# A change to a kernel

A Trainium2 kernel in raw Bass. Each change is traced through the code before it is run; then its result is given, and at the end why.

## The inputs

From the reference program:

~~~python
kernel_name = 'mk_decoder_postln_d1_seqx_r8_5469e0'
~~~

The reference program's inputs, by name, type and shape:

~~~text
x: float32 [16, 64, 512]
ctx_4096: float32 [16, 64, 512]
L0_attn_Wq: float32 [512, 512]
L0_attn_Wk: float32 [512, 128]
L0_attn_Wv: float32 [512, 128]
L0_attn_Wo: float32 [512, 512]
L0_xattn_Wq: float32 [512, 64]
L0_xattn_Wkv: float32 [1024, 64]
L0_xattn_Wout: float32 [64, 512]
L0_xattn_b_out: float32 [64]
L0_xattn_g: float32 [1, 64, 1]
L0_ffn_gate_w: float32 [16, 512]
L0_ffn_bias: float32 [16]
L0_ffn_Wg: float32 [16, 256, 512]
L0_ffn_Wu: float32 [16, 256, 512]
L0_ffn_Wd: float32 [16, 512, 256]
L0_ffn_Sg: float32 [256, 512]
L0_ffn_Su: float32 [256, 512]
L0_ffn_Sd: float32 [512, 256]
~~~

## The kernel

This version passes the check below. Parts that the changes do not touch are left out, as marked.

~~~python
from contextlib import ExitStack
import concourse.bass as bass
import concourse.mybir as mybir
import numpy as np
F32, F16, BF16 = mybir.dt.float32, mybir.dt.float16, mybir.dt.bfloat16
ALU = mybir.AluOpType
ACT = mybir.ActivationFunctionType
AX = mybir.AxisListType
B, S, H = 16, 64, 512
PAIRS = B // 2
HC = H // 128
NHQ, NHKV, D = 32, 8, 16
REP = NHQ // NHKV
NKV = NHKV * D
XH, XD = 8, 64
E, TOPK, I = 16, 4, 256
EPS = 1e-5
WS = 64.0
NEG = -1e30
WEXP = 2 * I * HC + H * I // 128
ZS = 16.0
def due(count):
    return not isinstance(count, int) or count > 0
def decoder_layer(nc, d):
    ctx = ExitStack()
    with ctx:
        def sb(name, shape, dt=F32):
            return ctx.enter_context(nc.sbuf_tensor(name, shape, dt))
        pairs_stack = ExitStack()
        def sb_pairs(name, shape, dt=F32):
            return pairs_stack.enter_context(nc.sbuf_tensor(name, shape, dt))
        def sem(name):
            return ctx.enter_context(nc.semaphore(name))
# ... lines 34 to 36 left out
        xres = sb("xres", [128, PAIRS, H])
# ... lines 38 to 42 left out
        before = sb("before", [128, E, E])
        rope = sb_pairs("rope", [128, 2, 16])
        kmask = sb_pairs("kmask", [128, NHKV])
        mask_q = sb_pairs("mask_q", [128, 128], BF16)
        mask_k = sb_pairs("mask_k", [128, NHKV, S], BF16)
# ... lines 48 to 50 left out
        wo = sb_pairs("wo", [128, REP, H])
        xwq_h = sb_pairs("xwq_h", [128, H], F16)
        xwq_l = sb_pairs("xwq_l", [128, H], F16)
        xwk_h = sb_pairs("xwk_h", [128, H], F16)
        xwk_l = sb_pairs("xwk_l", [128, H], F16)
# ... lines 56 to 63 left out
        gw_in = sb_pairs("gw_in", [128, HC, E])
        gw_h = sb_pairs("gw_h", [128, HC, E], F16)
        gw_l = sb_pairs("gw_l", [128, HC, E], F16)
        x_st = sb_pairs("x_st", [128, H])
        xt_st = sb_pairs("xt_st", [128, HC, 128])
        xt_h = sb_pairs("xt_h", [128, HC, 128], F16)
        xt_l = sb_pairs("xt_l", [128, HC, 128], F16)
# ... lines 71 to 80 left out
        o_t = sb_pairs("o_t", [128, REP, 2, S])
        y1 = sb_pairs("y1", [128, H])
# ... lines 83 to 86 left out
        ctx_st = sb_pairs("ctx_st", [128, H])
        ctxt_st = sb_pairs("ctxt_st", [128, 4, 128])
        cs = sb_pairs("cs", [128, 2, H], F16)
        xs = sb_pairs("xs", [128, 2, H], F16)
        kmx = sb_pairs("kmx", [128, 8])
        kng = sb_pairs("kng", [128, 8])
        ksum = sb_pairs("ksum", [128, 4, 2])
        krec = sb_pairs("krec", [128, 4, 2])
        k_e = sb_pairs("k_e", [128, 2, H])
        k_t = sb_pairs("k_t", [128, 2, 4, H])
        kx = sb_pairs("kx", [128, H])
# ... lines 98 to 103 left out
        mask_q_in = prob[:].rearrange("p b g m -> p (b g m)")[:, 0:128]
        mask_k_in = prob[:, 1, 0:NHKV, :]
        w_in = k_t[:].rearrange("p b t c -> p (b t c)")[:, 0:HC * 768].rearrange("p (c n) -> p c n", c=HC)
        xw_in = x_q[:].rearrange("p b t c -> p (b t c)")[:, 0:2 * H].rearrange("p (c n) -> p c n", c=2)
# ... lines 108 to 116 left out
        pa = ctx.enter_context(nc.psum_tensor("pa", [128, 1536], F32))
        pf = ctx.enter_context(nc.psum_tensor("pf", [128, 512], F32))
        pk = ctx.enter_context(nc.psum_tensor("pk", [128, 1024], F32))
        px = ctx.enter_context(nc.psum_tensor("px", [128, 1024], F32))
        pgu = pk[:].rearrange("p (i c) -> p i c", i=2)
        py = px[:].rearrange("p (i c) -> p i c", i=2)
        pzt = pf[:, 0:256]
        s_const, s_wraw = sem("s_const"), sem("s_wraw")
        s_setv, s_setp, s_seta = sem("s_setv"), sem("s_setp"), sem("s_seta")
        s_ld_xt, s_ld_x, s_ld_c, s_ld_ct = (sem(n) for n in ("s_ld_xt", "s_ld_x", "s_ld_c", "s_ld_ct"))
        s_xh, s_xl, s_qkv, s_rope, s_vbd = (sem(n) for n in ("s_xh", "s_xl", "s_qkv", "s_rope", "s_vbd"))
        s_qkt, s_qts, s_kbd, s_sc = (sem(n) for n in ("s_qkt", "s_qts", "s_kbd", "s_sc"))
        s_amax, s_asub, s_aexp, s_asum, s_arec = (sem(n) for n in ("s_amax", "s_asub", "s_aexp", "s_asum", "s_arec"))
        s_anorm, s_pt, s_pts, s_pv, s_ot, s_wo = (sem(n) for n in ("s_anorm", "s_pt", "s_pts", "s_pv", "s_ot", "s_wo"))
        s_ln1, s_rs1 = sem("s_ln1"), sem("s_rs1")
        s_ch, s_cl, s_x1h, s_x1l = (sem(n) for n in ("s_ch", "s_cl", "s_x1h", "s_x1l"))
        s_kmm, s_kmax, s_kneg, s_kexp, s_ktr, s_kts = (sem(n) for n in ("s_kmm", "s_kmax", "s_kneg", "s_kexp", "s_ktr", "s_kts"))
        s_kx, s_kxs, s_m, s_krec, s_mts = (sem(n) for n in ("s_kx", "s_kxs", "s_m", "s_krec", "s_mts"))
        s_qmm, s_qmax, s_qsub, s_qexp, s_qsum, s_qrec = (sem(n) for n in ("s_qmm", "s_qmax", "s_qsub", "s_qexp", "s_qsum", "s_qrec"))
        s_qnorm, s_qtr, s_xq = (sem(n) for n in ("s_qnorm", "s_qtr", "s_xq"))
        s_fin, s_oc, s_osq, s_var, s_vln, s_rst = (sem(n) for n in ("s_fin", "s_oc", "s_osq", "s_var", "s_vln", "s_rst"))
        s_ln2, s_rs2, s_x2st, s_x2t, s_xfh, s_xfl, s_gate, s_score = (
# ... lines 139 to 141 left out
        s_whi, s_wlo, s_route, s_gu, s_sg, s_z, s_zt, s_zh, s_zl, s_y, s_acc = (
# ... lines 143 to 156 stand in the diff
               ("gw", gw_in), ("gbias", gbias), ("before", before)]
        with nc.Block() as block:
            @block.sync
            def _(sp):
# ... lines 161 to 167 left out
                def load_k(j):
                    if due(2 * j):
                        sp.wait_ge(s_cl, 2 * j)
                    sp.dma_start(ctx_st[:], d["ctx"][bass.ds(j, 1)].rearrange("o p h -> (o p) h")).then_inc(s_ld_c, 16)
# ... lines 172 to 178 stand in the diff
                for name, tile in RAW[:1]:
                    sp.dma_start(tile[:], d[name]).then_inc(s_wraw, 16)
                load_a(0)
                for name, tile in CONSTS:
                    sp.dma_start(tile[:], d[name]).then_inc(s_const, 16)
# ... lines 184 to 195 stand in the diff
                    for lo, n in ((0, 512), (512, 256)):
                        for i, (x, w) in enumerate(parts):
                            for c in range(HC):
                                mm = pe.matmul(pa[:, lo:lo + n], x[:, c, :], w[:, c, lo:lo + n],
                                               start=(i == 0 and c == 0), stop=(i == 2 and c == HC - 1))
# ... lines 201 to 208 stand in the diff
                    pe.wait_ge(s_vbd, 4 * j + 4)
                    pe.transpose(pa[:, 768:896],
                                 qk_cos[:, :, :, :].rearrange("p a b c -> p (a b c)")[:, H:H + NKV], ident[:]).then_inc(s_qkt, 1)
                def scores(j, b):
# ... lines 213 to 217 left out
                    for rp in range(2):
                        out = pa[:, 512 * rp:512 * rp + 512]
                        pe.matmul(out, mask_q[:], mask_k[:].rearrange("p g m -> p (g m)"), start=True, stop=False)
# ... lines 221 to 234 stand in the diff
                            lo = PT_BANK[t] + 256 * g + 128 * rp
                            mm = pe.transpose(pa[:, lo:lo + 128],
                                              prob[:, b, 8 * rp + 2 * gp:8 * rp + 2 * gp + 2, :].rearrange("p g m -> p (g m)"),
                                              ident[:])
                    mm.then_inc(s_pt, 1)
                def weigh_values(j):
# ... lines 241 to 254 stand in the diff
                    qkv(j)
                    turn_qk(j)
                    scores(j, 0)
                    scores(j, 1)
                    for t in range(4):
                        turn_prob(j, t)
                    weigh_values(j)
# ... lines 262 to 269 stand in the diff
                    pe.matmul(pk[:, 0:512], xwk_l[:, 128 * dt:128 * dt + 128], cs[:, b, :], start=False,
                              stop=True).then_inc(s_kmm, 1)
                def k_turn(j, u):
# ... lines 273 to 303 stand in the diff
                    pe.matmul(px[:, 0:512], xs[:, b, 128 * nt:128 * nt + 128], xwq_l[:], start=False,
                              stop=True).then_inc(s_qmm, 1)
                def q_turn(j, u):
                    pe.wait_ge(s_qnorm, 8 * j + u + 1)
                    if due(8 * j + u):
                        pe.wait_ge(s_xq, 8 * j + u)
                    for t in range(4):
                        mm = pe.transpose(px[:, 512 + 128 * t:640 + 128 * t], q_e[:, u % 2, 128 * t:128 * t + 128], ident[:])
                    mm.then_inc(s_qtr, 1)
# ... lines 313 to 320 stand in the diff
                                           start=(t == 0), stop=(t == 3))
                    mm.then_inc(s_fin, 1)
                def variance(j):
                    pe.wait_ge(s_osq, j + 1)
                    pe.matmul(pf[:], onesbd[:], osq[:], start=True, stop=True).then_inc(s_var, 1)
                def turn_x2(j):
                    pe.wait_ge(s_ln2, 4 * j + 4)
                    pe.wait_ge(s_vln, j + 1)
                    for c in range(HC):
                        mm = pe.transpose(pf[:, 128 * c:128 * c + 128], x2_st[:, 128 * c:128 * c + 128], ident[:])
                    mm.then_inc(s_x2t, 1)
                def gate(j):
                    pe.wait_ge(s_xfl, j + 1)
                    pe.wait_ge(s_xfh, j + 1)
                    parts = [(xf_h, gw_h), (xf_h, gw_l), (xf_l, gw_h), (xf_l, gw_l)]
                    for i, (x, w) in enumerate(parts):
                        for c in range(HC):
# ... lines 338 to 388 stand in the diff
                        mm = pe.matmul(pf[64 * b:64 * b + 64, 64 * h:64 * h + 64], wv_in[:, h, :], wout_in[:, h, :],
                                       start=True, stop=True)
                mm.then_inc(s_setp, 1)
# ... lines 392 to 398 stand in the diff
                    act.wait_ge(s_ld_xt, 16 * (j + 1))
                    if due(j):
                        act.wait_ge(s_qkv, j)
                    act.activation(xt_h[:], xt_st[:], ACT.Copy).then_inc(s_xh, 1)
                def values(j):
# ... lines 404 to 411 left out
                def q_out(j):
                    act.wait_ge(s_qkt, j + 1)
                    if due(2 * j):
                        act.wait_ge(s_sc, 2 * j)
                    act.activation(q_t[:].rearrange("p b r q -> p r b q"),
                                   pa[:, 1024:1536].rearrange("p (r b q) -> p r b q", r=REP, b=2), ACT.Copy).then_inc(s_qts, 1)
# ... lines 418 to 424 stand in the diff
                    if t == 0:
# ... lines 426 to 429 left out
                def o_out(j):
                    act.wait_ge(s_pv, j + 1)
# ... lines 432 to 466 stand in the diff
                    act.wait_ge(s_ktr, 8 * j + u + 1)
# ... lines 468 to 470 left out
                    act.activation(k_t[:, b, :, 128 * dt:128 * dt + 128],
                                   pk[:, 512:1024].rearrange("p (t c) -> p t c", t=4), ACT.Copy).then_inc(s_kts, 1)
                def kx_out(j):
# ... lines 474 to 480 stand in the diff
                def q_tout(j, u):
                    b, nt = u // 4, u % 4
# ... lines 483 to 488 left out
                def centre(j):
                    act.wait_ge(s_fin, j + 1)
                    if due(4 * j - 3):
                        act.wait_ge(s_ln2, 4 * j - 3)
                    act.activation(oc[:], pf[:], ACT.Identity, bias=bc[:]).then_inc(s_oc, 1)
                    act.wait_ge(s_oc, j + 1)
                    act.activation(osq[:], oc[:], ACT.Square).then_inc(s_osq, 1)
                def root_o(j):
                    act.wait_ge(s_var, j + 1)
                    act.activation(ort[:], pf[:], ACT.Ln, bias=eps[:]).then_inc(s_vln, 1)
                    act.wait_ge(s_vln, j + 1)
                    act.activation(ort[:], ort[:], ACT.Exp, scale=-0.5).then_inc(s_rst, 1)
                def root2(j):
                    act.wait_ge(s_ln2, 4 * j + 3)
                    act.activation(ln2[:], mv2[:, 1:2], ACT.Ln, bias=eps[:]).then_inc(s_rs2, 1)
                    act.wait_ge(s_rs2, 2 * j + 1)
                    act.activation(rstd2[:], ln2[:], ACT.Exp, scale=-0.5).then_inc(s_rs2, 1)
                def x2t_hi(j):
                    act.wait_ge(s_x2t, j + 1)
                    act.activation(xf_h[:, bass.ds(j, 1)].rearrange("p o c t -> p (o c t)"), pf[:], ACT.Copy).then_inc(s_xfh, 1)
                def score_out(j):
                    act.wait_ge(s_gate, j + 1)
                    act.activation(score[:, bass.ds(j, 1), :].rearrange("p o e -> p (o e)"), pf[:, 0:E], ACT.Exp,
                                   scale=-1 / WS).then_inc(s_score, 1)
                def attention(j):
# ... lines 514 to 516 left out
                    a_exp(j, 0)
                    a_exp(j, 1)
# ... lines 519 to 594 stand in the diff
                        dve.wait_ge(s_qkt, j)
                    qk = pa[:, 0:H + NKV].rearrange("p (a b c) -> p a b c", b=2, c=8)
# ... lines 597 to 605 left out
                def key_blocks(j):
                    dve.wait_ge(s_qkt, j + 1)
                    if due(2 * j):
                        dve.wait_ge(s_sc, 2 * j)
                    dve.tensor_tensor(kbd[:],
                                      pa[:, 768:896].rearrange("p (b m) -> p b m", b=2).unsqueeze(2).to_broadcast([128, 2, NHKV, S]),
                                      kmask[:].unsqueeze(1).unsqueeze(3).to_broadcast([128, 2, NHKV, S]), ALU.mult).then_inc(s_kbd, 1)
# ... lines 613 to 621 left out
                def a_total(j, b):
# ... lines 623 to 625 left out
                    if due(2 * j - 1 + b):
                        dve.wait_ge(s_anorm, 2 * j - 1 + b)
                    dve.reciprocal(arec[:, b, :], asum[:, b, :]).then_inc(s_arec, 1)
# ... lines 629 to 635 stand in the diff
                    dve.memset(pause[:], 0.0)
                    dve.bn_aggr(mv1[:], st1[:]).then_inc(s_ln1, 1)
                def norm1(j):
# ... lines 639 to 666 stand in the diff
                    dve.tensor_reduce(qmx[:, u, :], q, AX.X, ALU.max).then_inc(s_qmax, 1)
# ... lines 668 to 672 left out
                def q_total(j, u):
# ... lines 674 to 680 left out
                def k_sums(j):
                    dve.wait_ge(s_kexp, 8 * j + 8)
                    if due(j):
                        dve.wait_ge(s_mts, j)
                    dve.reciprocal(krec[:], ksum[:]).then_inc(s_krec, 1)
                def m_out(j):
                    dve.wait_ge(s_m, j + 1)
                    dve.wait_ge(s_krec, j + 1)
# ... lines 689 to 695 stand in the diff
                    dve.wait_ge(s_rst, j + 1)
                    dve.scalar_tensor_tensor(y2[:], oc[:], xvec[:, 1:2], ort[:], ALU.mult, ALU.mult).then_inc(s_ln2, 1)
# ... lines 698 to 705 left out
                def norm2(j):
                    dve.wait_ge(s_rs2, 2 * j + 2)
                    if due(j):
                        dve.wait_ge(s_x2st, j)
                    dve.tensor_scalar(x2_st[:], y2[:], mv2[:, 0:1], rstd2[:], ALU.subtract, ALU.mult).then_inc(s_ln2, 1)
                def x2t_lo(j):
                    dve.wait_ge(s_xfh, j + 1)
# ... lines 713 to 719 stand in the diff
                        a_softmax(j, b)
                    for b in range(2):
# ... lines 722 to 773 stand in the diff
                dve.wait_ge(s_wraw, 16 * len(RAW))
# ... lines 775 to 782 stand in the diff
                dve.wait_ge(s_setv, 9)
                dve.scalar_tensor_tensor(bc[:], bmean[:], -1 / XD, xvec[:, 0:1], ALU.mult, ALU.add).then_inc(s_setv, 1)
                dve.tensor_scalar(pmean[:], pmean[:], 1 / XD, None, ALU.mult).then_inc(s_setv, 1)
                dve.wait_ge(s_setv, 11)
                for b in range(2):
# ... lines 788 to 796 stand in the diff
                    pool.wait_ge(s_arec, 2 * j + b + 1)
                    pool.tensor_tensor(prob[:, b], prob[:, b], arec[:, b, :].unsqueeze(2).to_broadcast([128, 16, S]),
                                       ALU.mult).then_inc(s_anorm, 1)
                def q_norm(j, u):
                    pool.wait_ge(s_qrec, 8 * j + u + 1)
                    q = q_e[:, u % 2, :].rearrange("p (h d) -> p h d", d=XD)
                    pool.tensor_tensor(q, q, qrec[:, u, :].unsqueeze(2).to_broadcast([128, XH, XD]),
                                       ALU.mult).then_inc(s_qnorm, 1)
                def keep_x2(j):
# ... lines 806 to 824 stand in the diff
        sg = sb("sg", [128, 2, I])
# ... lines 826 to 983 left out
    wo = i["L0_attn_Wo"].reshape(NHKV, REP, D, H).transpose(1, 0, 2, 3).reshape(REP, 128, H)
# ... lines 985 to 993 left out
    mask_k = np.where(q[None, :] > q[:, None], np.float32(NEG), np.float32(0))[:, None, :].repeat(NHKV, 1)
    mask_q = np.tile(np.eye(S, dtype=np.float32), (1, 2))
    mask_q, mask_k = (np.concatenate([m, np.zeros_like(m)], 0) for m in (mask_q, mask_k))
# ... lines 997 to 1026 left out
~~~

## The check

Each version is built for the chip and then run in the instruction-level simulator with its race detector on. The run must end, and the outputs must be finite and agree with the reference within bounds. A version can fail by a data race, a semaphore race, a deadlock, NaN or inf, wrong values, a read of memory that it has not written, or a refusal by the build. The simulator fills memory that was never written with NaN and refuses most reads of bytes that still belong to an earlier tile. The race detector takes semaphore waits and drains, with what follows from them, as order. Queue order serves between TensorE's matmuls and transposes, except in the row-tile case below; on another engine it does not order a compute instruction's write after an earlier compute instruction's read, whatever the distance. It also counts as data races, when nothing orders them, two engines on one PSUM bank and 32-partition quadrant, reads included; two matmuls from different row tiles of one tiling mode into one bank and quadrant; and two Pool instructions in which different Q7 cores both read or both write the same 16 partitions, the cores being counted from each operand's start partition. A wait on an engine's compute instruction covers its earlier compute instructions. Most reads of SBUF or PSUM bytes last written under another tensor's name are refused, padding included.

## Change 1, to the kernel above

~~~diff
--- before.py
+++ after.py
@@ -143,14 +143,19 @@
             sem(n) for n in ("s_whi", "s_wlo", "s_route", "s_gu", "s_sg", "s_z", "s_zt", "s_zh", "s_zl", "s_y", "s_acc"))
         s_stat3, s_rs3, s_norm3 = sem("s_stat3"), sem("s_rs3"), sem("s_norm3")
         SETA, SETV = 5, 15
-        def walk(eng, attention, iteration, end):
+        def walk(eng, attention, iteration):
             attention(0)
-            iteration(0, True, False)
-            iteration(1, True, True)
+            iteration(0, True, True, False)
+            iteration(1, True, True, True)
             with eng.Fori(2, PAIRS - 1) as j:
-                iteration(j, True, True)
-            iteration(PAIRS - 1, False, True)
-            end(PAIRS - 1)
+                iteration(j, True, True, True)
+            iteration(PAIRS - 1, False, True, True)
+            iteration(PAIRS, False, False, True)
+        def q_tile(j, u, lag):
+            v = u - 2 - lag
+            return (j, v) if v >= 0 else (j - 1, v + 8)
+        def q_runs(j, u, lag, keys, prev):
+            return keys if u - 2 - lag >= 0 else prev
         CONSTS = [("ident", ident), ("rope", rope), ("kmask", kmask), ("mask_q", mask_q_in), ("mask_k", mask_k_in),
                   ("onesbd", onesbd)]
         RAW = [("wqkv", w_in), ("wo", wo), ("xw", xw_in), ("wv", wv_in), ("wout", wout_in), ("xvec", xvec),
@@ -172,7 +177,7 @@
                     if due(j):
                         sp.wait_ge(s_kx, j)
                     sp.dma_start(ctxt_st[:], d["ctxt"][bass.ds(j, 1)].rearrange("o p c t -> (o p) c t")).then_inc(s_ld_ct, 16)
-                def iteration(j, attend, finish):
+                def iteration(j, attend, keys, prev):
                     if attend:
                         load_a(j + 1)
                         load_k(j + 1)
@@ -184,12 +189,14 @@
                 for name, tile in RAW[1:]:
                     sp.dma_start(tile[:], d[name]).then_inc(s_wraw, 16)
                 load_k(0)
-                walk(sp, lambda j: None, iteration, lambda j: None)
+                walk(sp, lambda j: None, iteration)
             @block.tensor
             def _(pe):
                 def qkv(j):
                     pe.wait_ge(s_xh, j + 1)
                     pe.wait_ge(s_xl, j + 1)
+                    if due(j):
+                        pe.wait_ge(s_ot, j)
                     if due(4 * j - 3):
                         pe.wait_ge(s_ln1, 4 * j - 3)
                     parts = [(xt_h, wqkv_h), (xt_h, wqkv_l), (xt_l, wqkv_h)]
@@ -201,8 +208,6 @@
                     mm.then_inc(s_qkv, 1)
                 def turn_qk(j):
                     pe.wait_ge(s_rope, 4 * j + 4)
-                    if due(j):
-                        pe.wait_ge(s_ot, j)
                     for r in range(REP):
                         pe.transpose(pa[:, 1024 + 128 * r:1152 + 128 * r],
                                      qk_cos[:, :, :, :].rearrange("p a b c -> p (a b c)")[:, 128 * r:128 * r + 128], ident[:])
@@ -221,14 +226,14 @@
                         mm = pe.matmul(out, q_t[:, b, 2 * rp:2 * rp + 2, :].rearrange("p r q -> p (r q)"),
                                        kbd[:, b].rearrange("p g m -> p (g m)"), start=False, stop=True)
                     mm.then_inc(s_sc, 1)
-                PT_BANK = [1024, 1024, 0, 512]
+                PT_BANK = [1024, 0, 512, 1024]
                 def turn_prob(j, t):
                     b, half = t // 2, t % 2
                     pe.wait_ge(s_anorm, 2 * j + b + 1)
                     if t == 1:
+                        pe.wait_ge(s_asub, 2 * j + 2)
+                    if t == 3:
                         pe.wait_ge(s_pts, 4 * j + 1)
-                    if t == 2:
-                        pe.wait_ge(s_asub, 2 * j + 2)
                     for g in range(2):
                         gp = 2 * half + g
                         for rp in range(2):
@@ -241,14 +246,14 @@
                     for b in range(2):
                         pe.wait_ge(s_pts, 4 * j + 2 * b + 2)
                         for gp in range(4):
-                            mm = pe.matmul(pa[32 * gp:32 * gp + 32, 1024 + 256 * b:1280 + 256 * b],
+                            mm = pe.matmul(pa[32 * gp:32 * gp + 32, 256 * b:256 * b + 256],
                                            vbd[:, b, gp].rearrange("p g d -> p (g d)"), prob_t[:, b, gp, :],
                                            start=True, stop=True)
                     mm.then_inc(s_pv, 1)
                 def out_proj(j):
                     pe.wait_ge(s_ot, j + 1)
                     for r in range(REP):
-                        mm = pe.matmul(pa[:, 0:512], o_t[:, r].rearrange("p b q -> p (b q)"), wo[:, r, :],
+                        mm = pe.matmul(pa[:, 512:1024], o_t[:, r].rearrange("p b q -> p (b q)"), wo[:, r, :],
                                        start=(r == 0), stop=(r == REP - 1))
                     mm.then_inc(s_wo, 1)
                 def attention(j):
@@ -262,8 +267,8 @@
                     out_proj(j)
                 def k_product(j, u):
                     b, dt = u // 4, u % 4
-                    if u == 0:
-                        pe.wait_ge(s_cl, 2 * j + 2)
+                    if dt == 0:
+                        pe.wait_ge(s_cl, 2 * j + b + 1)
                     if due(8 * j + u):
                         pe.wait_ge(s_kexp, 8 * j + u)
                     pe.matmul(pk[:, 0:512], xwk_h[:, 128 * dt:128 * dt + 128], cs[:, b, :], start=True, stop=False)
@@ -273,31 +278,30 @@
                     pe.wait_ge(s_kexp, 8 * j + u + 1)
                     if due(8 * j + u):
                         pe.wait_ge(s_kts, 8 * j + u)
-                    if u == 0:
-                        if due(j):
-                            pe.wait_ge(s_mts, j)
                     for t in range(4):
                         mm = pe.transpose(pk[:, 512 + 128 * t:640 + 128 * t], k_e[:, u % 2, 128 * t:128 * t + 128], ident[:])
                     mm.then_inc(s_ktr, 1)
                 def k_contract(j):
                     pe.wait_ge(s_kts, 8 * j + 8)
                     pe.wait_ge(s_ld_ct, 16 * (j + 1))
+                    if due(j):
+                        pe.wait_ge(s_score, j)
                     for t in range(4):
                         for b in range(2):
-                            mm = pe.matmul(pk[64 * b:64 * b + 64, 0:512], ctxt_st[:, t, 64 * b:64 * b + 64], k_t[:, b, t, :],
+                            mm = pe.matmul(pf[64 * b:64 * b + 64, :], ctxt_st[:, t, 64 * b:64 * b + 64], k_t[:, b, t, :],
                                            start=(t == 0), stop=(t == 3))
                     mm.then_inc(s_kx, 1)
                 def k_matrix(j):
                     pe.wait_ge(s_kxs, j + 1)
                     for h in range(XH):
                         p = 64 * (h % 2)
-                        mm = pe.matmul(pk[p:p + 64, 512 + 128 * (h // 2):640 + 128 * (h // 2)], kx[:, 64 * h:64 * h + 64],
+                        mm = pe.matmul(pf[p:p + 64, 128 * (h // 2):128 * (h // 2) + 128], kx[:, 64 * h:64 * h + 64],
                                        pbd[:, h].rearrange("p b o -> p (b o)"), start=True, stop=True)
                     mm.then_inc(s_m, 1)
                 def q_product(j, u):
                     b, nt = u // 4, u % 4
-                    if u == 0:
-                        pe.wait_ge(s_x1l, 2 * j + 2)
+                    if nt == 0:
+                        pe.wait_ge(s_x1l, 2 * j + b + 1)
                     if due(8 * j + u):
                         pe.wait_ge(s_qsub, 8 * j + u)
                     pe.matmul(px[:, 0:512], xs[:, b, 128 * nt:128 * nt + 128], xwq_h[:], start=True, stop=False)
@@ -313,8 +317,6 @@
                 def final(j):
                     pe.wait_ge(s_mts, j + 1)
                     pe.wait_ge(s_xq, 8 * j + 8)
-                    if due(j):
-                        pe.wait_ge(s_score, j)
                     for t in range(4):
                         for b in range(2):
                             mm = pe.matmul(pf[64 * b:64 * b + 64, :], m_t[:, t, b, :], x_q[:, b, t, :],
@@ -338,51 +340,52 @@
                             mm = pe.matmul(pf[:, 0:E], x[:, bass.ds(j, 1), c, :].rearrange("p o t -> p (o t)"), w[:, c, :],
                                            start=(i == 0 and c == 0), stop=(i == 3 and c == HC - 1))
                     mm.then_inc(s_gate, 1)
-                def end(j):
-                    final(j)
-                    variance(j)
-                    turn_x2(j)
-                    gate(j)
-                def iteration(j, attend, finish):
-                    k_product(j, 0)
-                    q_product(j, 0)
-                    if finish:
-                        final(j - 1)
-                    if attend:
-                        qkv(j + 1)
-                    k_turn(j, 0)
-                    k_product(j, 1)
-                    q_product(j, 1)
-                    if finish:
-                        variance(j - 1)
-                    if attend:
-                        turn_qk(j + 1)
-                    for u in range(2, 8):
-                        k_turn(j, u - 1)
-                        q_turn(j, u - 2)
-                        k_product(j, u)
-                        q_product(j, u)
+                def iteration(j, attend, keys, prev):
+                    for u in range(8):
+                        qj, qu = q_tile(j, u, 0)
+                        tj, tu = q_tile(j, u, 1)
+                        if keys:
+                            k_product(j, u)
+                        if q_runs(j, u, 0, keys, prev):
+                            q_product(qj, qu)
+                        if prev:
+                            if u == 0:
+                                k_contract(j - 1)
+                            if u == 3:
+                                final(j - 1)
+                            if u == 5:
+                                turn_x2(j - 1)
+                            if u == 6:
+                                gate(j - 1)
                         if attend:
+                            if u == 5:
+                                turn_prob(j + 1, 0)
+                                turn_prob(j + 1, 1)
+                            if u == 6:
+                                turn_prob(j + 1, 2)
+                                turn_prob(j + 1, 3)
+                            if u == 7:
+                                weigh_values(j + 1)
+                        if keys:
+                            k_turn(j, u)
+                        if q_runs(j, u, 1, keys, prev):
+                            q_turn(tj, tu)
+                        if prev:
+                            if u == 1:
+                                k_matrix(j - 1)
+                            if u == 3:
+                                variance(j - 1)
+                        if attend:
+                            if u == 0:
+                                qkv(j + 1)
+                            if u == 1:
+                                turn_qk(j + 1)
                             if u == 2:
                                 scores(j + 1, 0)
                             if u == 3:
                                 scores(j + 1, 1)
-                            if u >= 4:
-                                turn_prob(j + 1, u - 4)
-                        if finish:
-                            if u == 4:
-                                turn_x2(j - 1)
-                            if u == 6:
-                                gate(j - 1)
-                    k_turn(j, 7)
-                    q_turn(j, 6)
-                    if attend:
-                        weigh_values(j + 1)
-                    k_contract(j)
-                    q_turn(j, 7)
-                    if attend:
-                        out_proj(j + 1)
-                    k_matrix(j)
+                            if u == 7:
+                                out_proj(j + 1)
                 pe.wait_ge(s_wraw, 16 * len(RAW))
                 for h in range(XH):
                     for b in range(2):
@@ -392,7 +395,7 @@
                 pe.wait_ge(s_const, 16 * len(CONSTS))
                 pe.wait_ge(s_setv, SETV)
                 pe.wait_ge(s_seta, SETA)
-                walk(pe, attention, iteration, end)
+                walk(pe, attention, iteration)
             @block.scalar
             def _(act):
                 def split_x(j):
@@ -418,7 +421,7 @@
                 def a_exp(j, b):
                     act.wait_ge(s_asub, 2 * j + b + 1)
                     act.activation(prob[:, b], prob[:, b], ACT.Exp, scale=D ** -0.5).then_inc(s_aexp, 1)
-                PT_BANK = [1024, 1024, 0, 512]
+                PT_BANK = [1024, 0, 512, 1024]
                 def prob_out(j, t):
                     b, half = t // 2, t % 2
                     act.wait_ge(s_pt, 4 * j + t + 1)
@@ -432,35 +435,33 @@
                     if due(j):
                         act.wait_ge(s_wo, j)
                     act.activation(o_t[:].rearrange("p r b q -> p b r q"),
-                                   pa[:, 1024:1536].rearrange("p (b r q) -> p b r q", r=REP, b=2), ACT.Copy).then_inc(s_ot, 1)
+                                   pa[:, 0:512].rearrange("p (b r q) -> p b r q", r=REP, b=2), ACT.Copy).then_inc(s_ot, 1)
                 def root1(j):
                     act.wait_ge(s_ln1, 4 * j + 3)
                     act.activation(ln1[:], mv1[:, 1:2], ACT.Ln, bias=eps[:]).then_inc(s_rs1, 1)
                     act.wait_ge(s_rs1, 2 * j + 1)
                     act.activation(rstd1[:], ln1[:], ACT.Exp, scale=-0.5).then_inc(s_rs1, 1)
-                def split_c(j):
+                def split_c(j, b):
                     act.wait_ge(s_ld_c, 16 * (j + 1))
-                    if due(8 * j):
-                        act.wait_ge(s_kmm, 8 * j)
-                    for b in range(2):
-                        act.activation(cs[64 * b:64 * b + 64, b, :], ctx_st[64 * b:64 * b + 64, :], ACT.Copy).then_inc(s_ch, 1)
-                def split_x1(j):
+                    if due(8 * j - 4 + 4 * b):
+                        act.wait_ge(s_kmm, 8 * j - 4 + 4 * b)
+                    act.activation(cs[64 * b:64 * b + 64, b, :], ctx_st[64 * b:64 * b + 64, :], ACT.Copy).then_inc(s_ch, 1)
+                def split_x1(j, b):
                     act.wait_ge(s_ln1, 4 * j + 4)
-                    if due(8 * j):
-                        act.wait_ge(s_qmm, 8 * j)
-                    for b in range(2):
-                        act.activation(xs[64 * b:64 * b + 64, b, :],
-                                       xres[64 * b:64 * b + 64, bass.ds(j, 1), :].rearrange("p o h -> p (o h)"),
-                                       ACT.Copy).then_inc(s_x1h, 1)
+                    if due(8 * j - 4 + 4 * b):
+                        act.wait_ge(s_qmm, 8 * j - 4 + 4 * b)
+                    act.activation(xs[64 * b:64 * b + 64, b, :],
+                                   xres[64 * b:64 * b + 64, bass.ds(j, 1), :].rearrange("p o h -> p (o h)"),
+                                   ACT.Copy).then_inc(s_x1h, 1)
                 def k_exp(j, u):
                     b, dt = u // 4, u % 4
-                    act.wait_ge(s_kneg, 8 * j + u + 1)
+                    act.wait_ge(s_kmax, 8 * j + u + 1)
                     if due(8 * j + u - 1):
                         act.wait_ge(s_ktr, 8 * j + u - 1)
                     if u == 0:
                         if due(j):
                             act.wait_ge(s_krec, j)
-                    act.activation(k_e[:, u % 2, :], pk[:, 0:512], ACT.Exp, bias=kng[:, u:u + 1], scale=1 / WS,
+                    act.activation(k_e[:, u % 2, :], pk[:, 0:512], ACT.Exp, bias=kmx[:, u:u + 1], scale=-1.0,
                                    accum_out=ksum[:, dt, b:b + 1]).then_inc(s_kexp, 1)
                 def k_out(j, u):
                     b, dt = u // 4, u % 4
@@ -474,7 +475,7 @@
                     act.wait_ge(s_kx, j + 1)
                     if due(j):
                         act.wait_ge(s_m, j)
-                    act.activation(kx[:], pk[:, 0:512], ACT.Copy).then_inc(s_kxs, 1)
+                    act.activation(kx[:], pf[:], ACT.Copy).then_inc(s_kxs, 1)
                 def q_exp(j, u):
                     act.wait_ge(s_qsub, 8 * j + u + 1)
                     act.activation(q_e[:, u % 2, :], q_e[:, u % 2, :], ACT.Exp, scale=1 / WS).then_inc(s_qexp, 1)
@@ -519,76 +520,74 @@
                     for t in range(4):
                         prob_out(j, t)
                     o_out(j)
+                    split_c(j, 0)
+                    split_c(j, 1)
                     root1(j)
-                    split_c(j)
-                    split_x1(j)
-                def end(j):
-                    centre(j)
-                    root_o(j)
-                    root2(j)
-                    x2t_hi(j)
-                    score_out(j)
-                def iteration(j, attend, finish):
-                    if attend:
-                        split_x(j + 1)
-                    k_exp(j, 0)
-                    if finish:
-                        centre(j - 1)
-                    if attend:
-                        values(j + 1)
-                    q_exp(j, 0)
-                    k_out(j, 0)
-                    k_exp(j, 1)
-                    q_exp(j, 1)
-                    if finish:
-                        root_o(j - 1)
-                    if attend:
-                        q_out(j + 1)
-                    for u in range(2, 8):
-                        k_out(j, u - 1)
-                        q_tout(j, u - 2)
-                        if finish and u == 3:
-                            root2(j - 1)
-                        k_exp(j, u)
-                        q_exp(j, u)
-                        if attend:
-                            if u in (3, 4):
-                                a_exp(j + 1, u - 3)
-                            if u >= 5:
-                                prob_out(j + 1, u - 5)
-                        if finish:
+                    split_x1(j, 0)
+                    split_x1(j, 1)
+                def iteration(j, attend, keys, prev):
+                    for u in range(8):
+                        qj, qu = q_tile(j, u, 0)
+                        tj, tu = q_tile(j, u, 2)
+                        if attend and u == 0:
+                            split_x(j + 1)
+                        if prev and keys and u == 0:
+                            root1(j)
+                        if q_runs(j, u, 2, keys, prev):
+                            q_tout(tj, tu)
+                        if keys:
+                            k_exp(j, u)
+                        if prev:
+                            if u == 1:
+                                kx_out(j - 1)
+                            if u == 4:
+                                root_o(j - 1)
+                        if q_runs(j, u, 0, keys, prev):
+                            q_exp(qj, qu)
+                        if keys and prev and u == 1:
+                            split_x1(j, 0)
+                        if keys:
+                            k_out(j, u)
+                        if keys and prev and u == 0:
+                            split_c(j, 1)
+                        if keys and prev and u == 2:
+                            split_x1(j, 1)
+                        if prev:
+                            if u == 3:
+                                centre(j - 1)
+                            if u == 4:
+                                root2(j - 1)
                             if u == 5:
                                 x2t_hi(j - 1)
                             if u == 6:
                                 score_out(j - 1)
-                    k_out(j, 7)
-                    q_tout(j, 6)
-                    if attend:
-                        prob_out(j + 1, 3)
-                        o_out(j + 1)
-                    q_tout(j, 7)
-                    kx_out(j)
-                    if attend:
-                        root1(j + 1)
-                        split_c(j + 1)
-                        split_x1(j + 1)
+                        if attend:
+                            if u == 1:
+                                values(j + 1)
+                            if u == 2:
+                                q_out(j + 1)
+                            if u in (3, 4):
+                                a_exp(j + 1, u - 3)
+                            if u == 5:
+                                prob_out(j + 1, 0)
+                                prob_out(j + 1, 1)
+                            if u == 6:
+                                prob_out(j + 1, 2)
+                                prob_out(j + 1, 3)
+                                split_c(j + 1, 0)
+                            if u == 7:
+                                o_out(j + 1)
                 act.preload_act_table_set("natural_log_exp_and_others")
                 act.wait_ge(s_wraw, 16 * len(RAW))
                 for lo in range(0, HC, 2):
                     act.activation(wqkv_h[:, lo:lo + 2, :], w_in[:, lo:lo + 2, :], ACT.Copy, scale=WS).then_inc(s_seta, 1)
                 act.activation(xwq_h[:], xw_in[:, 0, :], ACT.Copy, scale=WS).then_inc(s_seta, 1)
-                act.activation(xwk_h[:], xw_in[:, 1, :], ACT.Copy, scale=WS).then_inc(s_seta, 1)
+                act.activation(xwk_h[:], xw_in[:, 1, :], ACT.Copy, scale=-1.0).then_inc(s_seta, 1)
                 act.activation(gw_h[:], gw_in[:], ACT.Copy, scale=WS).then_inc(s_seta, 1)
                 act.wait_ge(s_setv, SETV)
-                walk(act, attention, iteration, end)
+                walk(act, attention, iteration)
             @block.vector
             def _(dve):
-                def split_x(j):
-                    dve.wait_ge(s_ld_xt, 16 * (j + 1))
-                    dve.wait_ge(s_xh, j + 1)
-                    if due(j):
-                        dve.wait_ge(s_qkv, j)
-                    dve.tensor_tensor(xt_l[:], xt_st[:], xt_h[:], ALU.subtract).then_inc(s_xl, 1)
                 def rotate(j):
                     dve.wait_ge(s_qkv, j + 1)
                     if due(j):
@@ -629,7 +628,7 @@
                 def norm1_stats(j):
                     dve.wait_ge(s_wo, j + 1)
                     dve.wait_ge(s_ld_x, 16 * (j + 1))
-                    dve.tensor_tensor(y1[:], pa[:, 0:512], x_st[:], ALU.add).then_inc(s_ln1, 1)
+                    dve.tensor_tensor(y1[:], pa[:, 512:1024], x_st[:], ALU.add).then_inc(s_ln1, 1)
                     dve.wait_ge(s_ln1, 4 * j + 1)
                     dve.bn_stats(st1[:], y1[:]).then_inc(s_ln1, 1)
                     dve.wait_ge(s_ln1, 4 * j + 2)
@@ -639,28 +638,11 @@
                     dve.wait_ge(s_rs1, 2 * j + 2)
                     dve.tensor_scalar(xres[:, bass.ds(j, 1), :].rearrange("p o h -> p (o h)"), y1[:], mv1[:, 0:1], rstd1[:],
                                       ALU.subtract, ALU.mult).then_inc(s_ln1, 1)
-                def split_c(j):
-                    dve.wait_ge(s_ch, 2 * j + 2)
-                    if due(8 * j):
-                        dve.wait_ge(s_kmm, 8 * j)
-                    for b in range(2):
-                        dve.tensor_tensor(cs[64 - 64 * b:128 - 64 * b, b, :], ctx_st[64 * b:64 * b + 64, :],
-                                          cs[64 * b:64 * b + 64, b, :], ALU.subtract).then_inc(s_cl, 1)
-                def split_x1(j):
-                    dve.wait_ge(s_x1h, 2 * j + 2)
-                    if due(8 * j):
-                        dve.wait_ge(s_qmm, 8 * j)
-                    for b in range(2):
-                        dve.tensor_tensor(xs[64 - 64 * b:128 - 64 * b, b, :],
-                                          xres[64 * b:64 * b + 64, bass.ds(j, 1), :].rearrange("p o h -> p (o h)"),
-                                          xs[64 * b:64 * b + 64, b, :], ALU.subtract).then_inc(s_x1l, 1)
                 def k_max(j, u):
                     dve.wait_ge(s_kmm, 8 * j + u + 1)
-                    dve.tensor_reduce(kmx[:, u:u + 1], pk[:, 0:512], AX.X, ALU.max).then_inc(s_kmax, 1)
-                    dve.wait_ge(s_kmax, 8 * j + u + 1)
                     if due(8 * j - 7 + u):
                         dve.wait_ge(s_kexp, 8 * j - 7 + u)
-                    dve.tensor_scalar(kng[:, u:u + 1], kmx[:, u:u + 1], -1 / WS, None, ALU.mult).then_inc(s_kneg, 1)
+                    dve.tensor_reduce(kmx[:, u:u + 1], pk[:, 0:512], AX.X, ALU.min).then_inc(s_kmax, 1)
                 def q_max(j, u):
                     q = px[:, 0:512].rearrange("p (h d) -> p h d", d=XD)
                     dve.wait_ge(s_qmm, 8 * j + u + 1)
@@ -689,7 +671,7 @@
                     if due(j):
                         dve.wait_ge(s_fin, j)
                     dve.scalar_tensor_tensor(m_t[:].rearrange("p t b o -> p (t b) o"),
-                                             pk[:, 512:1024].rearrange("p (g o) -> p g o", o=XD), XD ** -0.5,
+                                             pf[:].rearrange("p (g o) -> p g o", o=XD), XD ** -0.5,
                                              krec[:].rearrange("p t b -> p (t b)").unsqueeze(2).to_broadcast([128, 8, XD]),
                                              ALU.mult, ALU.mult).then_inc(s_mts, 1)
                 def norm2_stats(j):
@@ -713,7 +695,6 @@
                     dve.tensor_tensor(xf_l[:, bass.ds(j, 1)].rearrange("p o c t -> p (o c t)"), pf[:],
                                       xf_h[:, bass.ds(j, 1)].rearrange("p o c t -> p (o c t)"), ALU.subtract).then_inc(s_xfl, 1)
                 def attention(j):
-                    split_x(j)
                     rotate(j)
                     key_blocks(j)
                     for b in range(2):
@@ -722,52 +703,43 @@
                         a_total(j, b)
                     norm1_stats(j)
                     norm1(j)
-                    split_c(j)
-                    split_x1(j)
-                def end(j):
-                    norm2_stats(j)
-                    norm2(j)
-                    x2t_lo(j)
-                def iteration(j, attend, finish):
-                    if attend:
-                        split_x(j + 1)
-                    k_max(j, 0)
-                    q_max(j, 0)
-                    if attend:
-                        rotate(j + 1)
-                    k_max(j, 1)
-                    q_max(j, 1)
-                    q_total(j, 0)
-                    if attend:
-                        key_blocks(j + 1)
-                    for u in range(2, 8):
-                        k_max(j, u)
-                        q_max(j, u)
-                        q_total(j, u - 1)
-                        if finish and u == 2:
-                            norm2_stats(j - 1)
-                        if finish and u == 3:
-                            norm2(j - 1)
-                        if finish and u == 5:
-                            x2t_lo(j - 1)
+                def iteration(j, attend, keys, prev):
+                    for u in range(8):
+                        qj, qu = q_tile(j, u, 0)
+                        tj, tu = q_tile(j, u, 1)
+                        if u == 0 and prev:
+                            k_sums(j - 1)
+                        if keys:
+                            k_max(j, u)
+                        if q_runs(j, u, 0, keys, prev):
+                            q_max(qj, qu)
+                        if keys and prev and u == 0:
+                            norm1_stats(j)
+                        if prev:
+                            if u == 2:
+                                m_out(j - 1)
+                            if u == 5:
+                                norm2(j - 1)
+                            if u == 6:
+                                x2t_lo(j - 1)
+                        if q_runs(j, u, 1, keys, prev):
+                            q_total(tj, tu)
+                        if keys and prev and u == 0:
+                            norm1(j)
                         if attend:
+                            if u == 1:
+                                rotate(j + 1)
                             if u == 2:
+                                key_blocks(j + 1)
+                            if u == 3:
                                 a_softmax(j + 1, 0)
-                            if u == 3:
-                                a_softmax(j + 1, 1)
                             if u == 4:
                                 a_total(j + 1, 0)
+                                a_softmax(j + 1, 1)
                             if u == 5:
                                 a_total(j + 1, 1)
-                    q_total(j, 7)
-                    k_sums(j)
-                    if attend:
-                        norm1_stats(j + 1)
-                    m_out(j)
-                    if attend:
-                        norm1(j + 1)
-                        split_c(j + 1)
-                        split_x1(j + 1)
+                        if prev and u == 4:
+                            norm2_stats(j - 1)
                 dve.memset(vbd[:], 0.0).then_inc(s_setv, 1)
                 dve.memset(pbd[:], 0.0).then_inc(s_setv, 1)
                 dve.memset(eps[:], EPS).then_inc(s_setv, 1)
@@ -775,8 +747,9 @@
                 dve.wait_ge(s_const, 16 * len(CONSTS))
                 dve.wait_ge(s_seta, SETA)
                 for raw, hi, lo in ((w_in[:], wqkv_h[:], wqkv_l[:]), (xw_in[:, 0, :], xwq_h[:], xwq_l[:]),
-                                    (xw_in[:, 1, :], xwk_h[:], xwk_l[:]), (gw_in[:], gw_h[:], gw_l[:])):
+                                    (gw_in[:], gw_h[:], gw_l[:])):
                     dve.scalar_tensor_tensor(lo, raw, WS, hi, ALU.mult, ALU.subtract).then_inc(s_setv, 1)
+                dve.scalar_tensor_tensor(xwk_l[:], xw_in[:, 1, :], -1.0, xwk_h[:], ALU.mult, ALU.subtract).then_inc(s_setv, 1)
                 dve.tensor_reduce(bmean[:], xvec[:, 2:2 + XD], AX.X, ALU.add).then_inc(s_setv, 1)
                 dve.wait_ge(s_setp, 1)
                 dve.tensor_reduce(pmean[:], pf[:].rearrange("p (h o) -> p h o", o=XD), AX.X, ALU.add).then_inc(s_setv, 1)
@@ -788,9 +761,7 @@
                     rows = slice(64 * b, 64 * b + 64)
                     dve.tensor_tensor(pbd[rows, :, b, :], pf[rows, :].rearrange("p (h o) -> p h o", o=XD),
                                       pmean[rows, :].unsqueeze(2).to_broadcast([64, XH, XD]), ALU.subtract).then_inc(s_setv, 1)
-                dve.tensor_copy(mask_q[:], mask_q_in).then_inc(s_setv, 1)
-                dve.tensor_copy(mask_k[:], mask_k_in).then_inc(s_setv, 1)
-                walk(dve, attention, iteration, end)
+                walk(dve, attention, iteration)
             @block.gpsimd
             def _(pool):
                 def a_norm(j, b):
@@ -806,19 +777,53 @@
                     pool.wait_ge(s_ln2, 4 * j + 4)
                     pool.wait_ge(s_x2t, j + 1)
                     pool.tensor_copy(xres[:, bass.ds(j, 1), :].rearrange("p o h -> p (o h)"), x2_st[:]).then_inc(s_x2st, 1)
+                def split_x(j):
+                    pool.wait_ge(s_ld_xt, 16 * (j + 1))
+                    pool.wait_ge(s_xh, j + 1)
+                    if due(j):
+                        pool.wait_ge(s_qkv, j)
+                    pool.tensor_tensor(xt_l[:], xt_st[:], xt_h[:], ALU.subtract).then_inc(s_xl, 1)
+                def split_c(j, b):
+                    pool.wait_ge(s_ch, 2 * j + b + 1)
+                    if due(8 * j - 4 + 4 * b):
+                        pool.wait_ge(s_kmm, 8 * j - 4 + 4 * b)
+                    pool.tensor_tensor(cs[64 - 64 * b:128 - 64 * b, b, :], ctx_st[64 * b:64 * b + 64, :],
+                                       cs[64 * b:64 * b + 64, b, :], ALU.subtract).then_inc(s_cl, 1)
+                def split_x1(j, b):
+                    pool.wait_ge(s_x1h, 2 * j + b + 1)
+                    if due(8 * j - 4 + 4 * b):
+                        pool.wait_ge(s_qmm, 8 * j - 4 + 4 * b)
+                    pool.tensor_tensor(xs[64 - 64 * b:128 - 64 * b, b, :],
+                                       xres[64 * b:64 * b + 64, bass.ds(j, 1), :].rearrange("p o h -> p (o h)"),
+                                       xs[64 * b:64 * b + 64, b, :], ALU.subtract).then_inc(s_x1l, 1)
                 def attention(j):
+                    split_x(j)
                     a_norm(j, 0)
                     a_norm(j, 1)
-                def iteration(j, attend, finish):
+                    split_c(j, 0)
+                    split_c(j, 1)
+                    split_x1(j, 0)
+                    split_x1(j, 1)
+                def iteration(j, attend, keys, prev):
                     for u in range(8):
-                        q_norm(j, u)
-                        if attend and u == 3:
-                            a_norm(j + 1, 0)
-                        if attend and u == 4:
-                            a_norm(j + 1, 1)
-                        if finish and u == 6:
+                        tj, tu = q_tile(j, u, 1)
+                        if attend and u == 0:
+                            split_x(j + 1)
+                        if q_runs(j, u, 1, keys, prev):
+                            q_norm(tj, tu)
+                        if keys and prev:
+                            if u == 0:
+                                split_c(j, 1)
+                            if u in (1, 2):
+                                split_x1(j, u - 1)
+                        if attend:
+                            if u in (4, 5):
+                                a_norm(j + 1, u - 4)
+                            if u == 6:
+                                split_c(j + 1, 0)
+                        if prev and u == 5:
                             keep_x2(j - 1)
-                walk(pool, attention, iteration, keep_x2)
+                walk(pool, attention, iteration)
         pairs_stack.close()
         w_h = sb("w_h", [128, 2, WEXP], F16)
         w_l = sb("w_l", [128, 2, WEXP], F16)
~~~

### Trace

1. The hunks, in order.
- `walk` loses `end`, passes `(attend, keys, prev)` and adds `iteration(PAIRS, False, False, True)`. `q_tile` and `q_runs` are new. `SETA, SETV = 5, 15` is context there.
- Sync: only the `iteration` signature and the `walk` call.
- PE: `s_ot` moves into `qkv`; `PT_BANK` becomes `[1024, 0, 512, 1024]`; `weigh_values` goes to `pa[:, 0:512]`, `out_proj` to `pa[:, 512:1024]`; `k_contract` and `k_matrix` move from `pk` to `pf`; the waits on `s_cl` and `s_x1l` go per half; the schedule is new.
- ACT: `o_out` reads `pa[:, 0:512]`; `split_c` and `split_x1` per half; `k_exp` waits on `s_kmax`, with bias `kmx` and scale -1.0; `kx_out` reads `pf`; the schedule is new; `xwk_h` takes scale -1.0.
- DVE: the splits are removed; `k_max` is a min and `kng` and `s_kneg` go unused; `m_out` reads `pf`; the schedule is new; `xwk_l` is made separately; the two `mask_q`/`mask_k` copies with their `s_setv` increments are removed.
- Pool: gains `split_x`, `split_c`, `split_x1` and a new schedule.

2. New `walk`, with PAIRS = 8. `iteration(0, True, True, False)`, `iteration(1, ...)`, a loop over 2..6, `iteration(7, False, True, True)`, then `iteration(8, False, False, True)`. `q_tile(0, 2, 0)` gives (0, 0); `q_tile(1, 0, 0)` gives (0, 6); `q_tile(8, 1, 0)` gives (7, 7). With keys False, `q_runs` is true only for u < 2 at lag 0, u < 3 at lag 1 and u < 4 at lag 2, so the last trip covers query tiles 6 and 7 of pair 7 at lag 0, 5 to 7 at lag 1 and 4 to 7 at lag 2. All 64 query tiles are issued. The indices close.

3. Key sign. `xwk_h` is f16(-w) and `xwk_l` is -w - `xwk_h`, so `pk` holds minus the keys. The min of `pk` is minus the largest key, and `exp(-pk + kmx)` is exp(k - kmax). The old factor WS disappears from both sides. `s_kmax` counts one per tile as before, and the WAR wait `s_kexp >= 8*j - 7 + u` now stands before the reduce that writes `kmx[:, u]`, whose earlier reader was exp number 8(j-1)+u+1. This closes.

4. The `pf` traffic. `k_contract(j-1)` waits `s_score >= j-1`, the last reader of the previous gate. `kx_out` reads after `s_kx`; `k_matrix` waits `s_kxs`; `m_out` waits `s_m`; `final` waits `s_mts`. Each access follows the one before by a semaphore. For the first tile, pair 0, the set-up reads of `pf` by DVE are covered by PE's `s_setv` wait, provided that wait is met. That leads to the count.

5. Set-up count on `s_setv`, before the change. Memsets of `vbd`, `pbd`, `eps`: 3. Four low-half products: 7. `bmean`: 8. `pmean` reduce: 9, which agrees with `dve.wait_ge(s_setv, 9)`. `bc` and the `pmean` scaling: 11, which agrees with `dve.wait_ge(s_setv, 11)`. Two `pbd` products: 13. `mask_q` and `mask_k` copies: 15, which equals SETV.

6. The same count after the change. Memsets: 3. The loop now has three tuples: 6. The separate `xwk_l` instruction: 7. `bmean`: 8, `pmean`: 9, so the wait for 9 is met. `bc` and `pmean`: 11, so the wait for 11 is met. `pbd` twice: 13. Then comes `walk(dve, attention, iteration)`. Nothing is added for the two removed lines
`dve.tensor_copy(mask_q[:], mask_q_in).then_inc(s_setv, 1)` and
`dve.tensor_copy(mask_k[:], mask_k_in).then_inc(s_setv, 1)`.
The final value is 13.

7. Could another engine supply the missing two? ACT's set-up increments `s_seta` only: two `wqkv_h` pieces, `xwq_h`, `xwk_h`, `gw_h`, which is 5 = SETA. PE's set-up increments `s_setp`. The set-up DMAs on sync increment `s_wraw` and `s_const`. Pool's block has no set-up and goes straight to its walk. Function bodies left out are unchanged, and the old total of exactly 15 is already explained by DVE. So no printed line raises `s_setv` beyond 13.

8. Who waits for 15? PE: `pe.wait_ge(s_setv, SETV)` before `walk(pe, ...)`. ACT: `act.wait_ge(s_setv, SETV)` before `walk(act, ...)`. Both stop there, with 13 < 15. DVE enters `attention(0)`, where `rotate(0)` does `dve.wait_ge(s_qkv, 1)`; `s_qkv` comes from PE in its walk, so DVE stops. Pool's `split_x(0)` does `pool.wait_ge(s_xh, 1)`; `s_xh` comes from ACT's walk, so Pool stops. Sync stops at `load_k(1)` at the latest, where `sp.wait_ge(s_cl, 2)` needs Pool's `split_c`. All five queues stand.

9. Does something fail before that stop? The set-up order is otherwise unchanged: `xwk_l` is written by DVE after `s_wraw` and after `s_seta >= 5`, and reads `xw_in` and `xwk_h` under those waits. Its operands are SBUF tensors with an F16 output, like the instruction it replaces. PE's `pf` writes precede DVE's reads through `s_setp`. No race or NaN appears in the part that runs.

10. The removed copies have a second effect. `scores` still reads `mask_q[:]` and `mask_k[:]`, while CONSTS loads only `mask_q_in` and `mask_k_in`, which are views of `prob`. Both BF16 tiles would be unwritten at their first read. That read lies in PE's walk, behind the wait for 15, so it is never reached.

11. Remaining places, briefly. Pool's half-splits use SBUF only, so no PSUM rule is touched. `split_c(b)` waits `s_ch >= 2j+b+1` and the `s_kmm` count of the tile that last read that half: for j = 1, b = 0 that is 4, and for b = 1 it is 8. In `turn_prob`, t = 1 in bank 0 waits for both subtractions, and t = 3 waits for `prob_out(0)` to free bank 1024. `qkv(j+1)` writes `pa[:, 0:512]` after `s_ot >= j+1`, and columns 512:768 after the `s_ln1` wait that covers the `y1` read. These close.

12. Weighing. The certain and first-met fault is the semaphore shortfall: 13 increments against `SETV` = 15, on every schedule, stopping PE and ACT before any pair is processed. The unwritten mask tiles would come next but sit behind that wait. The forecast is a hang.

Verdict before the run: it deadlocks (chance of passing: 2 in 100).

### Result

The version deadlocked.

~~~text
DeadlockException: Deadlock detected!
simulate(): machine quiescent with 24 timeline(s) still parked — deadlock:
  core 0 I-136: parked on SemWait { wait: SyncWait { sync_type: semaphore, id: 102, ant_name: Some("s_setv"), wait_mode: sem_ge_imm, wait_value: Some(15), wait_reg: None }, receive_overhead_ns: 12 }
  core 0 I-1388: parked on SemWait { wait: SyncWait { sync_type: semaphore, id: 102, ant_name: Some("s_setv"), wait_mode: sem_ge_imm, wait_value: Some(15), wait_reg: None }, receive_overhead_ns: 4 }
  core 0 I-2063: parked on SemWait { wait: SyncWait { sync_type: semaphore, id: 111, ant_name: Some("s_qkv"), wait_mode: sem_ge_imm, wait_value: Some(1), wait_reg: None }, receive_overhead_ns: 7 }
[cut]
~~~

## Trying a fix

Steps 5 to 8 found this fault. The message shows two timelines parked on `s_setv` for 15, the `SETV` waits, and one on `s_qkv` for 1, `rotate(0)`; the rest is cut. Restoring both mask copies supplies the missing two increments and the data of step 10; lowering `SETV` would leave the masks unwritten.

~~~diff
--- before.py
+++ after.py
@@ -762,4 +762,6 @@
                     dve.tensor_tensor(pbd[rows, :, b, :], pf[rows, :].rearrange("p (h o) -> p h o", o=XD),
                                       pmean[rows, :].unsqueeze(2).to_broadcast([64, XH, XD]), ALU.subtract).then_inc(s_setv, 1)
+                dve.tensor_copy(mask_q[:], mask_q_in).then_inc(s_setv, 1)
+                dve.tensor_copy(mask_k[:], mask_k_in).then_inc(s_setv, 1)
                 walk(dve, attention, iteration)
             @block.gpsimd
~~~

The copies bring `s_setv` from 13 to 15 and fill both mask tiles before PE and ACT pass. They read `prob` before anything in the walks can overwrite it. The main risk was hidden behind the stop: Pool's new half-splits start at partition 64 in some operands, so other Q7 cores touch partitions that full-width Pool instructions also touch, without a wait between them. That leaves the outcome near even. Chance of passing: 52 in 100.

The patched version failed with a data race.

~~~text
RaceCondition: Serialization hazard (Pool instruction with Q7 core 0 reading SBUF partitions 64-79 then Pool instruction with Q7 core 4 reading SBUF partitions 64-79): the earlier instruction is Pool instruction #12 and engine Pool is only synchronized with Pool instructions through #8 when the current instruction issues; two Q7 cores both reading, or both writing, the same 16 SBUF partitions at the same time can corrupt data and hang the Pool engine (seen on trn2 hardware). Make the Pool engine wait for the earlier instruction's completion before it issues the current one.
Earlier instruction:
I-2826 :  PL TensorTensor wait:S[s_x1h]>=2 out=[dt.float16@xs_set+512:[[1024, 64], [1, 512]]] in=[dt.float32@xres_set+262144:[[4096, 64], [1, 512]], dt.float16@xs_set+66048:[[1024, 64], [1, 512]]] op=AluOpType.subtract  update:S[s_x1l]++1
Current instruction:
[cut]
~~~

### A second try, on top of the first

The first fault is gone: the run passes `SETV` and now meets a race that it hid. Instruction #12, waiting `s_x1h` >= 2, is `split_x1(0, 1)`; its reads start at partition 64, so Q7 core 0 serves 64-79. The current line is cut; next in Pool's queue is `split_x(1)`, full-width, where core 4 serves them. Pool is synchronized only through #8. The change set this off by moving the half-splits to Pool. A repair needs order at both borders. Waits on `s_cl` and `s_x1l` after each half-split cover the exit. `q_norm` stands before each half-split, or run of them, in `iteration`, so a wait on its `s_qnorm` count at u = 0, 1, 2 and 6 covers the entry, `split_x` and `keep_x2` included. In `attention`, `s_ch` already follows both `a_norm` calls.

~~~diff
--- before.py
+++ after.py
@@ -792,4 +792,5 @@
                     pool.tensor_tensor(cs[64 - 64 * b:128 - 64 * b, b, :], ctx_st[64 * b:64 * b + 64, :],
                                        cs[64 * b:64 * b + 64, b, :], ALU.subtract).then_inc(s_cl, 1)
+                    pool.wait_ge(s_cl, 2 * j + b + 1)
                 def split_x1(j, b):
                     pool.wait_ge(s_x1h, 2 * j + b + 1)
@@ -799,4 +800,5 @@
                                        xres[64 * b:64 * b + 64, bass.ds(j, 1), :].rearrange("p o h -> p (o h)"),
                                        xs[64 * b:64 * b + 64, b, :], ALU.subtract).then_inc(s_x1l, 1)
+                    pool.wait_ge(s_x1l, 2 * j + b + 1)
                 def attention(j):
                     split_x(j)
@@ -815,4 +817,6 @@
                             q_norm(tj, tu)
                         if keys and prev:
+                            if u < 3:
+                                pool.wait_ge(s_qnorm, 8 * tj + tu + 1)
                             if u == 0:
                                 split_c(j, 1)
@@ -823,4 +827,5 @@
                                 a_norm(j + 1, u - 4)
                             if u == 6:
+                                pool.wait_ge(s_qnorm, 8 * tj + tu + 1)
                                 split_c(j + 1, 0)
                         if prev and u == 5:
~~~

Every border between a half-width and a full-width Pool instruction now has a completed instruction before it. Each new wait asks for a count that Pool's own earlier instructions supply, so none can deadlock, and later increments come behind the wait in the same queue. What remains is a fault further along the new schedule, in ordering against left-out bodies or in the numbers, which neither run has reached. Chance of passing: 82 in 100.

The patched version passed the check.

The pass confirms that `s_setv` reaches 15, and that the waits at the Pool borders remove the reported race. The patched version was not run on a chip. It cures both faults and keeps the splits on Pool, but gives up overlap between Q7 cores there. The waits between two neighbouring half-splits order more than needed, since their operands use the same cores. No run tested the four Pool hunks singly.

## Why change 1 failed

Two rules decide the case. A `wait_ge` needs its full count; this comes from the code and the message. The Trainium skill's page on debugging hangs lists unsatisfiable semaphore waits as a cause, so a chip would hang too (not run). Before the change the two mask copies closed the count of 15.

The second rule is the check's: two Pool instructions in which different Q7 cores both read, or both write, the same 16 partitions need order between them, whatever bytes they touch. The cores are counted from each operand's start partition. The Trainium skill's page on the GPSIMD engine gives the ground for it: consecutive Pool instructions are not a barrier between Q7 cores. On a chip the message names corrupt data and a hung Pool engine.

Before the change the printed Pool instructions spanned all 128 partitions, so core 4 always served 64 to 79. The half-width splits ran on DVE, which has no such cores.

The trace in hindsight. Steps 5 and 6 decided the first fault: 15 increments before, 13 after. The result settles step 7's reliance on left-out lines, since `s_setv` never reached 15.

Step 11 is false where it ends "These close" over Pool's half-splits after checking only PSUM and counts. The first try's run met the fault at the border from `split_x1(0, 1)` to the next full-width instruction. The same slip stood at `u == 6`: `q_norm` spans 128 partitions, so core 4 writes 64 to 79, and `split_c(j + 1, 0)` then writes `cs[64:128]`, where core 0 writes 64 to 79. The waits in `split_c`, on `s_ch` and `s_kmm`, do not cover that `q_norm`. The patched version adds Pool waits on `s_cl`, `s_x1l` and `s_qnorm`.

Step 10's second fault, the unwritten masks, was never reached, because the copies that restore the count also write them.

To carry over. When a change moves or removes set-up instructions that carry an increment, recount the total against the constant the other engines wait for, and ask who now writes the removed destination. When half-partition operations move to Pool, compare the cores of each operand with those of neighbouring Pool instructions.
